# A change to a kernel

A Trainium2 kernel in raw Bass. Each change is traced through the code before it is run; then its result is given, and at the end why.

## The inputs

From the reference program:

~~~python
kernel_name = 'mk_seq_postln_d1_jaxref_r4_95c1f3'
~~~

The reference program's inputs, by name, type and shape:

~~~text
L0_attn_x: float32 [8, 1024, 256]
L0_attn_w_q: float32 [256, 256]
L0_attn_s_q: float32 []
L0_attn_b_q: float32 [256]
L0_attn_w_k: float32 [256, 256]
L0_attn_s_k: float32 []
L0_attn_b_k: float32 [256]
L0_attn_w_v: float32 [256, 256]
L0_attn_s_v: float32 []
L0_attn_b_v: float32 [256]
L0_attn_w_o: float32 [256, 256]
L0_attn_s_o: float32 []
L0_attn_b_o: float32 [256]
L0_ffn_w_gate: float32 [704, 256]
L0_ffn_w_up: float32 [704, 256]
L0_ffn_w_down: float32 [256, 704]
~~~

## The kernel

This version passes the check below. Parts that the changes do not touch are left out, as marked.

~~~python
import itertools
import math
from contextlib import ExitStack
from dataclasses import dataclass
from typing import Callable
import concourse.bass as bass
from concourse import mybir
F32 = mybir.dt.float32
F32R = mybir.dt.float32r
BF16 = mybir.dt.bfloat16
ALU = mybir.AluOpType
ACT = mybir.ActivationFunctionType
AX = mybir.AxisListType
P = 128
BANK = 512
NB, S, H = 8, 1024, 256
T = NB * S
NH, D = 16, 16
I = 704
BLK = 16
HC = H // P
GH = 4
NG = NH // GH
AV = 32
GP = GH // 2
HALF = P // 2
# ... lines 27 to 29 left out
DV = D + 1
NTILES = T // P
KR = SLOTS * D
KM = KR + 2
SCORE_ORDER = (1, 3, 0, 2)
ALONE_ORDER = (1, 0, 3, 2)
RING = 3
PR = 3
PAIRS = 3
LOADS = 16 * 4 * SLOTS
NGR = NB * NG
QH = S // BANK
SB = 16
MU = GH * (S // P)
AHEAD = 6
LEAD = 2 * AHEAD
# ... lines 46 to 52 stand in the diff
FLAT = STEP * 4.0 / 3.0
NUDGE = 1.0 - 2.0 ** -22
PRODUCTS = ((0, 0), (0, 1), (1, 0))
PROJECTED = ((0, 0), (1, 0), (0, 1))
MIDS = ((0.25, 0.5), (0.75, 0.5), (1.25, 0.5), (1.75, 0.5), (2.5, 1.0), (3.5, 1.0), (5.0, 2.0))
@dataclass
class Programs:
    sync: Callable
    gpsimd: Callable
    tensor: Callable
    scalar: Callable
    vector: Callable
class At:
    def __init__(self, r, k, unroll):
        self.r, self.k, self.u = r, k, unroll
    def plus(self, d):
        return At(self.r, self.k + d, self.u)
    def lin(self, a, c=0):
        return a * self.k + c if self.r is None else self.r * (a * self.u) + (a * self.k + c)
    def slot(self, n):
        return self.k % n
    def turn(self, n, a, c=0):
        if self.r is None:
            return a * (self.k // n) + c
        return self.r * (a * (self.u // n)) + (a * (self.k // n) + c)
    def ok(self, n):
        return self.r is not None or 0 <= self.k < n
def steps(eng, first, lo, hi, last, unroll):
    assert (hi - lo) % unroll == 0
    for k in range(first, lo):
        yield At(None, k, unroll)
    with eng.Fori(0, (hi - lo) // unroll, 1) as r:
        for j in range(unroll):
            yield At(r, lo + j, unroll)
    for k in range(hi, last):
        yield At(None, k, unroll)
def wait(eng, sem, n):
    if isinstance(n, int):
        if n > 0:
            eng.wait_ge(sem, n)
    else:
        assert n.min_val > 0
        eng.wait_ge(sem, n)
# ... lines 96 to 109 left out
class MaximaOut:
    def __init__(self, turned_rows, mrow, turned, parted, arrived):
        self.turned_rows, self.mrow, self.turned, self.parted, self.arrived = turned_rows, mrow, turned, parted, arrived
    def turn(self, nc, dve, negmax, i):
        wait(dve, self.parted, i.lin(2))
        nc.vector.transpose(self.turned_rows[:, :], negmax[:, i.slot(RING)]).then_inc(self.turned, 1)
    def part(self, nc, pool, i):
        pool.wait_ge(self.turned, i.lin(1, 1))
        wait(pool, self.arrived, i.lin(ARRIVED))
# ... lines 119 to 122 left out
    def into_stack(self, sp, qs, i):
        sp.wait_ge(self.parted, i.lin(2, 2))
        for part in range(2):
            rows = qs[KR + part:P:HALF, i.slot(RING)].bitcast(F32).rearrange("a j (t b q) -> a (j t) b q", b=P // BQ,
                                                                             q=BQ)
            for b in range(P // BQ):
                sp.dma_start(rows[:, :, b, :], self.mrow[b * BQ:(b + 1) * BQ, part].bitcast(F32)
                             ).then_inc(self.arrived, 16)
def build(nc, x, w_q, s_q, b_q, w_k, s_k, b_k, w_v, s_v, b_v, w_o, s_o, b_o, w_gate, w_up, w_down, out):
# ... lines 132 to 136 left out
    with ExitStack() as ctx:
        sb = lambda name, shape, dt=F32: ctx.enter_context(nc.sbuf_tensor(name, shape, dt))
        sem = lambda name: ctx.enter_context(nc.semaphore(name))
        local = lambda inner: lambda name, shape, dt=F32: inner.enter_context(nc.sbuf_tensor(name, shape, dt))
        ps = ctx.enter_context(nc.psum_tensor("ps", [P, 8, BANK], F32))
        ident = sb("ident", [P, P])
# ... lines 143 to 150 left out
        ks = sb("ks", [P, RING, GP, S], F32R)
# ... lines 152 to 155 left out
        craw = sb("craw", [P, QH, BANK])
        sums = sb("sums", [GH * SB, QH, BANK // SB])
        maxima_out = MaximaOut(turned_rows, mrow, sem("mrow_turned"), sem("mrow_parted"), sem("mrow_in"))
        qk_stored = [sem(f"qk_stored{j}") for j in range(2)]
        craw_ready = sem("craw_ready")
        craw_stored = [sem(f"craw_stored{j}") for j in range(QH)]
# ... lines 162 to 171 left out
        wt_psum = sem("wt_psum")
        wt_ready = sem("wt_ready")
        wt_split = sem("wt_split")
        scales_done = sem("scales_done")
        with ExitStack() as inner:
            sbi = local(inner)
            vals = sbi("vals", [P, NTILES, NH, DV])
            first = project(nc, sbi, sem, x_tok, (w_q, w_k, w_v, w_o), (s_q, s_k, s_v, s_o), (b_q, b_k, b_v, b_o),
                            (w_gate, w_up, w_down), amax_w, rcp_w, scales_done, qk_dram, vals, ps, ident, wT, s_all, b_col, b_row, numbers, weights_in, qk_consts_in,
                            vo_consts_in, qs, ks, stack_in, negmax, maxima_out, qk_stored, qk_float,
# ... lines 182 to 184 left out
        wguT = sb("wguT", [P, 2, HC, 2 * I], F32R)
        wdT = sb("wdT", [P, (I + P - 1) // P, H])
# ... lines 187 to 189 left out
        wd = sb("wd", [P, HC, I])
        third = feed(nc, sem, room, fq, buffers, x_tok, ctx_dram, rden_dram, out_tok, ps, ident, wT, s_all, b_row,
                     wguT, wd, wdT, wt_psum, wt_ready, wt_split, numbers, sums, craw_ready, craw_stored, rden_ready, rden_stored,
                     cin, xin, c_in, x_in)
        with ExitStack() as inner:
            second = attend(nc, local(inner), sem, room, qk_dram, vals, ctx_dram, rden_dram, ps, ident,
                            (w_gate, w_up, w_down), amax_w, rcp_w, scales_done, ffn_w_in, wguT, wdT, qs, ks, stack_in,
                            negmax, maxima_out, qk_stored, qk_float, v_ready, wt_ready, wt_split, craw, sums,
                            craw_ready, craw_stored, rden_ready, rden_stored, x_tok, cin, xin, c_in, x_in,
                            [fq[:, j * 4 * H:(j + 1) * 4 * H] for j in range(3)], wd, wt_psum, third)
        with nc.Block() as block:
            @block.sync
            def _(sp):
                first.sync(sp)
                second.sync(sp)
                third.sync(sp, range(TILES_RUN))
            @block.gpsimd
            def _(pool):
                first.gpsimd(pool)
                second.gpsimd(pool)
                third.gpsimd(pool, range(TILES_RUN))
            @block.tensor
            def _(pe):
                first.tensor(pe)
                second.tensor(pe)
                third.tensor(pe, range(FILL, TILES_RUN))
            @block.scalar
            def _(act):
                first.scalar(act)
                second.scalar(act)
                third.scalar(act, range(FILL, TILES_RUN))
            @block.vector
            def _(dve):
                first.vector(dve)
                second.vector(dve)
                third.vector(dve, range(FILL, TILES_RUN))
def project(nc, sb, sem, x_tok, ws, ss, bs, ffn_ws, amax_w, rcp_w, scales_done, qk_dram, vals, ps, ident, wT, s_all, b_col, b_row, numbers, weights_in,
            qk_consts_in, vo_consts_in, qs, ks, stack_in, negmax, maxima_out, qk_stored, qk_float, v_ready):
# ... lines 228 to 233 left out
    LAST = NTILES - S // P
    MX, QK, VV = 2, 4, 6
# ... lines 236 to 244 left out
    stage = sb("stage", [P, 8 * H])
# ... lines 246 to 278 left out
    def staged(job):
        if job == 2:
            return stage[:, 0:HC * I]
        return stage[0:I // 8, :]
    def chunks():
        return (At(None, k, 2) for k in range(NCH))
# ... lines 285 to 287 left out
    def sync(sp):
# ... lines 289 to 291 left out
        load_chunk(sp, At(None, 0, 2))
        load_weights(1)
        load_weights(2)
        load_chunk(sp, At(None, 1, 2))
        load_weights(3)
        def first_groups(i):
            for group, first in ((0, S // C), (1, TURN - 4)):
# ... lines 299 to 302 left out
                if first <= i.k < first + len(PARTS_Q):
                    for side, stack in enumerate((qs, ks)):
                        load_stack(sp, At(None, group, RING), side, i.k - first, qk_dram, stack, stack_in)
        def stage_weights(job):
            if job is None:
                return
            wait(sp, scales_done, 3 * job)
            src = (ffn_ws[2].rearrange("(c p) i -> p c i", p=P) if job == 2
                   else ffn_ws[job].rearrange("(j p) h -> p j h", p=I // 8))
            dst = staged(job).rearrange("p (c i) -> p c i", c=src.shape[1])
            sp.dma_start(dst, src).then_inc(stage_in, 16)
        for i in chunks():
            stage_weights(scale_job(i))
            first_groups(i)
            if i.k == TURN:
                maxima_out.into_stack(sp, qs, At(None, 0, RING))
# ... lines 319 to 324 left out
    def gpsimd(pool):
        nc.gpsimd.memset(ident[:, :], 0.0).then_inc(ident_zero, 1)
        pool.wait_ge(ident_zero, 1)
        nc.gpsimd.affine_select(out=ident[:, :], in_=ident[:, :], compare_op=ALU.not_equal, fill=1.0, base=0,
# ... lines 329 to 342 left out
        for half in range(2):
            top = half * HALF
            nc.gpsimd.memset(ks[top + P // 4:top + HALF, :, :, :].bitcast(F32), 1.0).then_inc(ones_ready, 1)
# ... lines 346 to 348 left out
        maxima_out.part(nc, pool, At(None, 0, RING))
    def tensor(pe):
        def weights_by_input(m):
# ... lines 352 to 354 left out
            for c in range(HC):
                for o in range(HC):
                    last = nc.tensor.transpose(ps[:, w_bank(m), c * H + o * P:c * H + (o + 1) * P],
                                               w_nat[:, m, o, c * P:(c + 1) * P], ident[:, :])
            last.then_inc(wT_psum, 1)
        def transpose_x(i):
            pe.wait_ge(x_in[i.slot(2)], i.turn(2, 16, 16))
            wait(pe, xT_ready, i.lin(1))
            for c in range(HC):
                for j in range(TJ):
                    last = nc.tensor.transpose(ps[:, c, j * P:(j + 1) * P],
                                               xin[:, i.slot(2), j, c * P:(c + 1) * P], ident[:, :])
            last.then_inc(xT_psum, 1)
        def max_unit(i, k):
# ... lines 369 to 374 left out
            wait(pe, max_read, u)
            for half in range(2):
                rows = slice(half * HALF, half * HALF + KR)
                last = nc.tensor.matmul(ps[:, MX + half, :], qs[rows, group, pair, t * P:(t + 1) * P],
                                        ks[rows, group, pair, bank * BANK:(bank + 1) * BANK],
                                        start=True, stop=True)
            last.then_inc(max_psum, 1)
        def queries_and_keys(i, m):
            wait(pe, qk_float, i.lin(4, m - 1))
            for n, (a, b) in enumerate(PROJECTED):
# ... lines 385 to 387 left out
                for c in range(HC):
                    last = nc.tensor.matmul(ps[:, QK + m % 2, :], wqk[:, a, m // 2, c, (m % 2) * P:(m % 2 + 1) * P],
                                            x_half[:, i.slot(2), c, :], start=n == 0 and c == 0,
                                            stop=n == len(PROJECTED) - 1 and c == HC - 1)
            last.then_inc(qk_psum, 1)
        def values(i, j):
            if j % 2 == 0:
                wait(pe, v_ready, i.lin(2, j // 2 - 1))
            for c in range(HC):
                last = nc.tensor.matmul(ps[:, VV + j // 2, (j % 2) * H:(j % 2 + 1) * H],
                                        xT[:, i.slot(2), c, j * P:(j + 1) * P], wT[:, 0, c, :],
                                        start=c == 0, stop=c == HC - 1)
            if j % 2 == 1:
                last.then_inc(v_psum, 1)
        pe.wait_ge(ident_ready, 1)
        weights_by_input(0)
        transpose_x(At(None, 0, 2))
        weights_by_input(1)
        weights_by_input(2)
        for i in chunks():
            if i.k == 1:
                weights_by_input(3)
            if 0 < i.k < NCH - 1:
                transpose_x(i.plus(1))
# ... lines 412 to 416 left out
            if i.k == 0:
                queries_and_keys(i, 1)
                transpose_x(i.plus(1))
# ... lines 420 to 438 left out
    def scalar(act):
        def copy_xT(i):
            act.wait_ge(xT_psum, i.lin(1, 1))
            if i.plus(2).ok(NCH):
                load_chunk(act, i.plus(2))
            wait(act, v_psum, i.lin(2, -2))
            nc.scalar.activation(xh[:, i.slot(2)], ps[:, 0:2, :], ACT.Copy).then_inc(xh_ready, 1)
            nc.scalar.activation(xT[:, i.slot(2)], ps[:, 0:2, :], ACT.Copy).then_inc(xT_ready, 1)
        def copy_weights(m):
            act.wait_ge(wT_psum, m + 1)
            dst = wqk[:, 0, m] if m < 2 else wT[:, m - 2]
            nc.scalar.activation(dst, ps[:, w_bank(m), :].rearrange("p (c o) -> p c o", c=HC),
                                 ACT.Copy).then_inc(wT_ready, 1)
        def copy_qk(i, m):
            act.wait_ge(qk_psum, i.lin(4, m + 1))
            wait(act, qk_split, i.lin(4, m - 1))
            nc.scalar.activation(qf[:, m % 2], ps[:, QK + m % 2, :], ACT.Identity,
                                 bias=b_col[:, m // 2, m % 2:m % 2 + 1],
                                 scale=s_all[:, m // 2:m // 2 + 1])
            nc.scalar.activation(parts[:, i.slot(2), m, 0], ps[:, QK + m % 2, :], ACT.Identity,
                                 bias=b_col[:, m // 2, m % 2:m % 2 + 1],
                                 scale=s_all[:, m // 2:m // 2 + 1]).then_inc(qk_float, 1)
        copy_weights(0)
        copy_xT(At(None, 0, 2))
        copy_weights(1)
        copy_weights(2)
        for i in chunks():
            if i.k == 1:
                copy_weights(3)
            if 0 < i.k < NCH - 1:
                copy_xT(i.plus(1))
            wait(act, qk_stored[i.slot(2)], i.turn(2, 64))
            if i.k == 0:
                act.wait_ge(qk_consts_in[0], 32)
            copy_qk(i, 0)
            copy_qk(i, 1)
            if i.k == 0:
                copy_xT(i.plus(1))
                act.wait_ge(qk_consts_in[1], 32)
            copy_qk(i, 2)
            copy_qk(i, 3)
    def vector(dve):
# ... lines 481 to 488 left out
        def whole_max(group, tiles, done):
            whole, first, second = (a.rearrange("p (h t) -> p h t", t=S // P)[:, :, 0:tiles]
                                    for a in (negmax[:, group], halfmax[:, group, 0], halfmax[:, group, 1]))
            dve.wait_ge(max_read, done)
            nc.vector.tensor_tensor(whole, first, second, ALU.min).then_inc(max_whole, 1)
# ... lines 494 to 519 left out
        def values(i, n):
            dve.wait_ge(v_psum, i.lin(2, n + 1))
            for j in (2 * n, 2 * n + 1):
                last = nc.vector.scalar_tensor_tensor(
# ... lines 524 to 527 left out
            last.then_inc(v_ready, 1)
        split_weights(0)
        split_x(At(None, 0, 2))
        split_weights(1)
        for i in chunks():
            if i.k == TURN:
                dve.wait_ge(max_whole, 1)
                maxima_out.turn(nc, dve, negmax, At(None, 0, RING))
            take_max(i, 0)
            if 0 < i.k < NCH - 1:
                split_x(i.plus(1))
# ... lines 539 to 541 left out
            if i.k == 0:
                split_x(i.plus(1))
                dve.wait_ge(vo_consts_in, 64)
                dve.wait_ge(wT_psum, 3)
            if i.k == NTILES // TJ - S // C:
# ... lines 547 to 555 left out
            weight_scales(scale_job(i.plus(-1)))
        whole_max(1, LEAD // GH, MU + LEAD)
    return Programs(sync, gpsimd, tensor, scalar, vector)
def ffn_weight_jobs(wgu, wd):
    np_ = wgu.shape[0]
    return [(wgu[:, 0].rearrange("p j (n e) -> p (j n) e", e=BLK), np_, 8 * H // BLK),
            (wgu[:, 1].rearrange("p j (n e) -> p (j n) e", e=BLK), np_, 8 * H // BLK),
            (wd[:, :, :].rearrange("p c (n e) -> p (c n) e", e=BLK), P, HC * I // BLK)]
def invert_sums(nc, dve, i, sums, craw_stored, rden_ready):
    for qh in range(QH):
        dve.wait_ge(craw_stored[qh], i.lin(32, 32))
    nc.vector.reciprocal(sums[:, :, :], sums[:, :, :]).then_inc(rden_ready, 1)
def store_rden(sp, i, rden_dram, sums, rden_ready, rden_stored):
    sp.wait_ge(rden_ready, i.lin(1, 1))
    n = i.lin(1)
    for qh in range(QH):
# ... lines 572 to 585 left out
def load_stack(eng, i, side, j, qk_dram, stack, stack_in):
# ... lines 587 to 589 left out
    for half in range(2):
        src = groups[part, bass.ds(i.lin(1), 1), half].rearrange("x d j n -> (x d) j n")
        at = half * HALF + j * D
        eng.dma_start(stack[at:at + D, n].bitcast(F32), src).then_inc(stack_in[n], 16)
def load_stacks(eng, i, qk_dram, qs, ks, stack_in):
    for side, stack in enumerate((qs, ks)):
        for j in range(len(PARTS_Q)):
            load_stack(eng, i, side, j, qk_dram, stack, stack_in)
def attend(nc, sb, sem, room, qk_dram, vals, ctx_dram, rden_dram, ps, ident, ffn_ws, amax_w, rcp_w,
           scales_done, ffn_w_in, wguT, wdT, qs, ks, stack_in, negmax, maxima_out, qk_stored, qk_float, v_ready, wt_ready, wt_split, craw, sums,
           craw_ready, craw_stored, rden_ready, rden_stored, x_tok, cin, xin, c_in, x_in, fq, wd,
           wt_psum, fill):
    KT = S // P
    ST = QH * KT
    SRING = 3
    MX, SC, PV = 0, 4, 7
    WB = I // 8
# ... lines 607 to 620 left out
    BARE = (NGR - 1) * ST - AHEAD
    BARE_BANKS = (0, 2, 3, 4)
    WT = 5
    PIECES = 4
    WEIGHTS_AT = 2 * (BARE + 1)
    FILL_PE = {(NGR - 1) * ST + 4: 1, (NGR - 1) * ST + 7: 2}
    FILL_ACT = {(NGR - 1) * ST + 6: (1, 1), (NGR - 1) * ST + 8: (2, 2), (NGR - 1) * ST + 11: (2, 1)}
# ... lines 628 to 641 left out
    def items():
        for g in range(1, NGR):
# ... lines 644 to 646 left out
    def groups():
        return (At(None, k, RING) for k in range(-1, NGR))
    def maxima(i, s):
        if s < ST - AHEAD:
            return i.plus(1), 2 * (s + AHEAD)
        return i.plus(2), 2 * (s - (ST - AHEAD))
    def sync(sp):
        projections_done(sp)
        def store(i, qh):
            sp.wait_ge(craw_ready, i.lin(QH, qh + 1))
# ... lines 657 to 659 left out
            if qh == 0:
                wait(sp, rden_stored, i.lin(16 * QH))
            sp.dma_start(sums[:, qh], craw[D:P:AV, qh, :].rearrange("h (s n) -> h s n", s=SB)
                         ).then_inc(craw_stored[qh], 16)
        for i in groups():
            if i.ok(NGR - 2):
                wait(sp, pv_done, i.lin(ST))
                load_stacks(sp, i.plus(2), qk_dram, qs, ks, stack_in)
            if i.k == 0:
                for j in range(2):
                    sp.dma_start(wgu[:, j], ffn_ws[j].rearrange("(j p) h -> p j h", p=WB)).then_inc(ffn_w_in[j], 16)
                sp.dma_start(wd[:, :, :], ffn_ws[2].rearrange("(c p) i -> p c i", p=P)).then_inc(ffn_w_in[2], 16)
            if i.plus(-1).ok(NGR):
                store_rden(sp, i.plus(-1), rden_dram, sums, rden_ready, rden_stored)
            if i.ok(NGR):
                store(i, 0)
            if i.ok(NGR - 1):
                maxima_out.into_stack(sp, qs, i.plus(1))
            if i.k == NGR - 3:
                for qh in range(QH):
                    sp.wait_ge(craw_stored[qh], 32 * (NGR - NG))
                sp.wait_ge(rden_stored, 16 * QH * (NGR - NG))
                sp.wait_ge(pv_done, ST * (NGR - NG))
                for n in range(0, 2 * (PAIRS - 1), 2):
                    load_context(sp, At(None, n, 2), ctx_dram, rden_dram, cin, c_in)
                    load_x(sp, At(None, n, 2), x_tok, xin, x_in)
            if i.ok(NGR):
                store(i, 1)
    def tensor(pe):
        def max_due(i, u):
            if u == 0:
                pe.wait_ge(stack_in[i.slot(RING)], i.turn(RING, LOADS, LOADS))
            wait(pe, max_read, item[i.k, u] - 1)
        def max_bank(i, u, bank):
            half, pair, t = max_tile_at(u)
            rows = slice(half * HALF, half * HALF + KR)
            return nc.tensor.matmul(ps[:, MX + 2 * (item[i.k, u] % 2) + bank, :],
                                    qs[rows, i.slot(RING), pair, t * P:(t + 1) * P],
                                    ks[rows, i.slot(RING), pair, bank * BANK:(bank + 1) * BANK],
                                    start=True, stop=True)
        def score_tile(i, s, n):
# ... lines 701 to 703 left out
            wait(pe, prob_ready, i.lin(ST * GH, scores_due(i, s, n)))
# ... lines 705 to 711 left out
            rows = slice(half * HALF, half * HALF + KM)
            nc.tensor.matmul(ps[:, score_bank(i, s, n), :],
                             ks[rows, slot, pair, kt * P:(kt + 1) * P],
                             qs[rows, slot, pair, qh * BANK:(qh + 1) * BANK],
                             start=True, stop=True).then_inc(score_psum, 1)
        def max_and_scores(j, u, ahead, first):
            if j is not None:
                max_due(j, u)
            for bank in range(QH):
                if j is not None:
                    last = max_bank(j, u, bank)
                    if bank == QH - 1:
                        last.then_inc(max_psum, 1)
                if ahead is not None:
                    score_tile(*ahead, first + bank)
        def values(i, s, half):
            qh, kt = divmod(s, KT)
            cols = slice(half * BANK // 2, (half + 1) * BANK // 2)
            if half == 0:
                pe.wait_ge(prob_ready, i.lin(ST * GH, (s + 1) * GH))
                if kt == 0:
                    wait(pe, craw_ready, i.lin(QH, qh))
                if i.k == 0 and s == 0:
                    pe.wait_ge(v_ready, 2 * (T // BANK))
            for h in range(GH):
                last = nc.tensor.matmul(ps[h * AV:h * AV + DV, PV, cols],
# ... lines 738 to 740 left out
            if half == 1:
                last.then_inc(pv_done, 1)
        def weights_across(n):
# ... lines 744 to 749 left out
            if piece == 0:
                wait(pe, wt_split, u)
            for j in (2 * piece, 2 * piece + 1):
                last = nc.tensor.transpose(ps[:, WT + j // 4, (j % 4) * WB:(j % 4 + 1) * WB],
                                           wgu[:, m, j, c * P:(c + 1) * P], ident[0:WB, 0:WB])
            if piece == PIECES - 1:
                last.then_inc(wt_psum, 1)
        for i in groups():
            for s in range(ST - 1 if i.k < 0 else 0, ST):
                ahead = (i.plus(1), 0) if s == ST - 1 else (i, s + 1)
                ahead = ahead if ahead[0].ok(NGR) else None
                j, u = maxima(i, s)
                j = j if j.ok(NGR) and i.k >= 0 else None
                max_and_scores(j, u, ahead, 0)
                before = (i, s - 1) if s else (i.plus(-1), ST - 1)
# ... lines 765 to 773 left out
                if before[0].ok(NGR):
                    values(*before, 0)
                max_and_scores(j, u + 1, ahead, 2)
                if before[0].ok(NGR):
                    values(*before, 1)
        for half in range(2):
            values(At(None, NGR - 1, RING), ST - 1, half)
    def scalar(act):
        def exps(i, s, tiles):
            wait(act, pv_done, i.lin(ST, s - (PR - 1)))
            for n in tiles:
                act.wait_ge(score_psum, i.lin(ST * GH, s * GH + n + 1))
                nc.scalar.activation(prob[:, prob_slot(i, s), score_order(i, s)[n], :],
                                     ps[:, score_bank(i, s, n), :],
                                     ACT.Exp, scale=float(D) ** -0.5).then_inc(prob_ready, 1)
        def copy_values(i, qh):
            act.wait_ge(pv_done, i.lin(ST, (qh + 1) * KT))
            wait(act, craw_stored[qh], i.lin(32))
            nc.scalar.activation(craw[:, qh], ps[:, PV, :], ACT.Copy).then_inc(craw_ready, 1)
        for i in groups():
            for s in range(ST):
                j, t = (i.plus(1), 0) if s == ST - 1 else (i, s + 1)
                before, qh = (i, s // KT - 1) if s else (i.plus(-1), QH - 1)
                if j.ok(NGR):
                    exps(j, t, range(0, GH - 1))
                if s % KT == 0 and before.ok(NGR):
                    copy_values(before, qh)
                if j.ok(NGR):
                    exps(j, t, range(GH - 1, GH))
                if number(i, s) in FILL_ACT:
                    k, lag = FILL_ACT[number(i, s)]
                    fill.scalar(act, [k], [lag])
        copy_values(At(None, NGR - 1, RING), QH - 1)
    def vector(dve):
        def weights_across(u):
            m, c = divmod(u, HC)
            dve.wait_ge(wt_psum, u + 1)
            across = ps[:, WT:WT + 2, 0:4 * WB]
            high, low = (wguT[:, part, c, m * I:(m + 1) * I].rearrange("p (b n) -> p b n", b=2)
                         for part in range(2))
            nc.vector.tensor_copy(high, across).then_inc(wt_ready, 1)
            dve.wait_ge(wt_ready, u + 1)
            nc.vector.tensor_tensor(low, across, high.bitcast(F32), ALU.subtract).then_inc(wt_split, 1)
        for i in groups():
            if i.k < 0:
                continue
            for s in range(ST):
                if i.k == NGR - 1 and s == 4:
                    for u in range(2 * HC):
                        weights_across(u)
                if s == 4 and i.plus(-1).ok(NGR):
                    invert_sums(nc, dve, i.plus(-1), sums, craw_stored, rden_ready)
                j, first = maxima(i, s)
                for u in (first, first + 1):
                    if j.ok(NGR):
# ... lines 829 to 833 left out
                    if s == ST - AHEAD and u == 0 and i.ok(NGR - 1):
                        dve.wait_ge(max_read, item[i.k + 1, MU - 1] + 1)
                        maxima_out.turn(nc, dve, negmax, i.plus(1))
        fill.vector(dve, range(FILL))
    def gpsimd(pool):
# ... lines 839 to 846 left out
        def next_maxima():
            maxima_out.part(nc, pool, At(None, group[0], RING))
# ... lines 849 to 854 left out
        for job, half in itertools.product(range(3), range(2)):
            w, np_, nb = ffn_weight_jobs(wgu, wd)[job]
            nb = nb // 2
            blocks = slice(half * nb, (half + 1) * nb)
# ... lines 859 to 874 left out
        while group[0] < NGR:
            next_maxima()
    return Programs(sync, gpsimd, tensor, scalar, vector)
def feed_buffers(sb):
    IC = (I + P - 1) // P
    NBX, NBH = H // BLK, I // BLK
    xb = sb("xb", [P, 2, H])
    ctxT = sb("ctxT", [P, 2, HC, P])
    stats = sb("stats", [P, 2, 6])
# ... lines 884 to 888 left out
    bend_of_h = sb("bend_of_h", [P, I])
    xm = sb("xm", [P, H], BF16)
    xqT = sb("xqT", [P, 2, HC, P], F32R)
    hs = sb("hs", [P, 2, 3, NBH])
    hm = sb("hm", [P, 2, I], BF16)
    hg = sb("hg", [P, I])
    hq = sb("hq", [P, I])
    hT = sb("hT", [P, IC, P])
    fin = sb("fin", [P, 2, H])
    return xb, ctxT, stats, mv, rstd, centre, xs, bend_of_x, bend_of_h, xm, xqT, hs, hm, hg, hq, hT, fin
def feed(nc, sem, room, first_room, buffers, x_tok, ctx_dram, rden_dram, out_tok, ps, ident, wT, s_all, b_row, wguT, wd, wdT,
# ... lines 900 to 907 stand in the diff
    def takes(room):
        taken = [0]
        def take(*shape):
            at = taken[0]
            taken[0] = at + math.prod(shape)
            part = room[:, at:taken[0]]
            return part if len(shape) == 1 else part.rearrange("p (a b) -> p a b", a=shape[0])
        return take
    take = takes(first_room)
    (xb, ctxT, stats, mv, rstd, centre, xs, bend_of_x, bend_of_h, xm, xqT, hs, hm, hg, hq, hT, fin) = buffers
    y = take(H)
    x1 = take(U, H)
    xn = take(H)
    xg = take(H)
    xq = take(H)
    take = takes(room)
    sg = take(I)
    h = take(I)
    hn = take(2, I)
# ... lines 927 to 936 stand in the diff
        return (At(None, k, U) for k in ks)
    def sync(sp, ks):
        def load(i):
            due(sp, "ctxT_ready", i.lin(1, 2 - 2 * PAIRS))
            load_context(sp, i, ctx_dram, rden_dram, cin, c_in)
            due(sp, "xb_ready", i.lin(1, 2 - 2 * PAIRS))
            load_x(sp, i, x_tok, xin, x_in)
        for i in each(ks):
            if i.k == RDEN_OUT:
                store_rden(sp, At(None, NGR - 1, U), rden_dram, sums, rden_ready, rden_stored)
            t = i.plus(2 * (PAIRS - 1))
            if i.k % 2 == 0 and t.ok(NT):
                load(t)
            if i.k == RDEN_DUE:
# ... lines 951 to 963 stand in the diff
            due(pe, "wo_used", t.lin(1))
            for c in range(HC):
                last = nc.tensor.matmul(ps[:, WO, 0:H], ctxT[:, t.slot(2), c, :], wT[:, 1, c, :],
                                        start=c == 0, stop=c == HC - 1)
            last.then_inc(sems["wo_psum"], 1)
        def gate_and_up(t):
            due(pe, "xqT_ready", t.lin(1, 1))
            due(pe, "h_made", t.lin(1))
            for n0 in range(0, 2 * I, BANK):
                n1 = min(n0 + BANK, 2 * I)
                for n, (a, b) in enumerate(PRODUCTS):
                    for c in range(HC):
                        last = nc.tensor.matmul(ps[:, GU + n0 // BANK, 0:n1 - n0], xqT[:, a, c, :],
                                                wguT[:, b, c, n0:n1], start=n == 0 and c == 0,
                                                stop=n == len(PRODUCTS) - 1 and c == HC - 1)
                if n0 < I <= n1:
                    last.then_inc(sems["gate_psum"], 1)
# ... lines 981 to 1018 stand in the diff
            order = ((3, x1_by_width), (1, output_projection), (6, down), (3, gate_and_up), (5, h_by_width))
            if i.k == FILL:
                pe.wait_ge(wt_split, 2 * HC)
                order = (order[1], order[0]) + order[2:]
            for lag, stage in order:
                if lag == 6 and 0 <= i.k - FILL < IC // 2:
# ... lines 1025 to 1031 stand in the diff
            link(nc.scalar.activation(centre[:, n, 1:2], centre[:, n, 0:1], ACT.Copy, scale=rstd[:, n, 1:2]))
            link.close()
        def output(t):
            due(act, "rstd2_ready", t.lin(1, 1))
            shift(t, 1, "shift2_chain")
            wait(act, stored[t.slot(2)], t.turn(2, 16))
            nc.scalar.activation(fin[:, t.slot(2)], z[:, t.slot(2)], ACT.Identity, bias=centre[:, 1, 1:2],
                                 scale=rstd[:, 1, 1:2]).then_inc(sems["fin_ready"], 1)
        def x1_normal(t):
            due(act, "rstd1_ready", t.lin(1, 1))
            shift(t, 0, "shift1_chain")
            due(act, "z_used", t.lin(1, 1 - U))
            nc.scalar.activation(x1[:, t.slot(U)], y[:, :], ACT.Identity, bias=centre[:, 0, 1:2],
                                 scale=rstd[:, 0, 1:2]).then_inc(sems["x1_ready"], 1)
        def silu(t):
            due(act, "gate_psum", t.lin(1, 1))
            due(act, "h_made", t.lin(1))
            gate = ps[:, GU:GU + 3, :].rearrange("p b n -> p (b n)")[:, 0:I]
# ... lines 1050 to 1062 stand in the diff
            nc.scalar.activation(bend_of_x[:, :], xn[:, :], ACT.Square,
                                 scale=BEND).then_inc(sems["xbend_ready"], 1)
            due(act, "xbend_ready", t.lin(1, 1))
            due(act, "xgrid_ready", t.lin(1))
            nc.scalar.activation(xm[:, :], bend_of_x[:, :], ACT.Identity,
                                 bias=numbers[:, 3:4]).then_inc(sems["xm_ready"], 1)
        def bend_h(t):
            n = t.slot(2)
            due(act, "hn_ready", t.lin(1, 1))
            nc.scalar.activation(bend_of_h[:, :], hn[:, n], ACT.Square,
                                 scale=BEND).then_inc(sems["hbend_ready"], 1)
            due(act, "hbend_ready", t.lin(1, 1))
            due(act, "hgrid_ready", t.lin(1, -1))
            nc.scalar.activation(hm[:, n], bend_of_h[:, :], ACT.Identity,
# ... lines 1077 to 1096 stand in the diff
                if lag == 3 and stage is copy_xqT and 0 <= i.k - FILL < IC // 2:
                    copy_wd(i.k - FILL)
    def vector(dve, ks):
        by = lambda a: a.rearrange("p (n e) -> p n e", e=BLK)
        class Grid:
            def __init__(self, t, chain, src, blocks, norm, magic):
                self.t, self.chain, self.src, self.blocks, self.norm, self.magic = (
                    t, sems[chain], src, blocks, norm, magic)
            def after(self, n):
                dve.wait_ge(self.chain, self.t.lin(3, n))
            def top(self):
# ... lines 1108 to 1117 left out
                nc.vector.reciprocal(self.blocks[:, 2], self.blocks[:, 1]).then_inc(self.chain, 1)
            def divide(self):
                self.after(3)
                n = self.blocks.shape[2]
                return nc.vector.scalar_tensor_tensor(
                    out=by(self.norm), in0=by(self.src), scalar=NUDGE,
                    in1=self.blocks[:, 2].unsqueeze(2).to_broadcast([P, n, BLK]), op0=ALU.mult,
                    op1=ALU.mult)
            def add(self, bent):
                due(dve, bent, self.t.lin(1, 1))
                return nc.vector.tensor_tensor(self.norm, self.norm, self.magic, ALU.add)
# ... lines 1129 to 1136 stand in the diff
            if on4:
                due(dve, "h_made", t4.lin(1, 1))
                due(dve, "hq_ready", t4.lin(1, -1))
                gh.top()
            if on2:
                due(dve, "x1_ready", t2.lin(1, 1))
# ... lines 1143 to 1149 stand in the diff
                gh.scale()
            if on2:
                due(dve, "xq_ready", t2.lin(1))
                gx.scale()
            if on4:
                gh.invert()
            if on2:
                gx.invert()
                gx.divide().then_inc(sems["xn_ready"], 1)
            if on4:
                gh.divide().then_inc(sems["hn_ready"], 1)
            if on1:
                due(dve, "wo_psum", t1.lin(1, 1))
                due(dve, "xb_ready", t1.lin(1, 1))
                due(dve, "x1_ready", t1.lin(1))
                nc.vector.scalar_tensor_tensor(out=y[:, :], in0=ps[:, WO, 0:H], scalar=s_all[:, 3:4],
                                               in1=xb[:, t1.slot(2)], op0=ALU.mult,
                                               op1=ALU.add).then_inc(sems["wo_used"], 1)
                due(dve, "wo_used", t1.lin(1, 1))
                nc.vector.bn_stats(stats[:, 0], y[:, :]).then_inc(sems["stats1_ready"], 1)
            if on2:
                gx.add("xm_ready").then_inc(sems["xsum_ready"], 1)
            if on1:
                due(dve, "stats1_ready", t1.lin(1, 1))
                due(dve, "rstd1_ready", t1.lin(1))
                nc.vector.bn_aggr(mv[:, 0], stats[:, 0]).then_inc(sems["mv1_ready"], 1)
            if on2:
# ... lines 1177 to 1200 stand in the diff
            link = Chain(pool, sems[chain], 1, t)
            link(nc.gpsimd.tensor_tensor(rstd[:, n, 0:1], mv[:, n, 1:2], numbers[:, 0:1], ALU.add))
            nc.gpsimd.tensor_tensor(rstd[:, n, 1:2], rstd[:, n, 0:1], numbers[:, 1:2],
                                    ALU.pow).then_inc(sems[name], 1)
            link.close()
        for i in each(ks):
            if i.ok(NT):
                n = i.slot(2)
                pair, half = (i.k // 2) % PAIRS, i.k % 2
                pool.wait_ge(c_in[pair], i.turn(2 * PAIRS, 32 * HC, 32 * HC))
# ... lines 1211 to 1214 left out
            if i.ok(NT):
# ... lines 1216 to 1219 left out
            t = i.plus(-1)
            if t.ok(NT):
# ... lines 1222 to 1224 left out
            t = i.plus(-2)
            if t.ok(NT):
                due(pool, "xgrid_ready", t.lin(1, 1))
                due(pool, "xt_psum", t.lin(1))
                nc.gpsimd.tensor_tensor(xq[:, :].rearrange("p (n e) -> p n e", e=BLK),
                                        xg[:, :].rearrange("p (n e) -> p n e", e=BLK),
                                        xs[:, 1].unsqueeze(2).to_broadcast([P, NBX, BLK]),
                                        ALU.mult).then_inc(sems["xq_ready"], 1)
            t = i.plus(-4)
            if t.ok(NT):
                due(pool, "hsum_ready", t.lin(1, 1))
                nc.gpsimd.tensor_tensor(hg[:, :], hn[:, t.slot(2)], hm[:, t.slot(2)],
                                        ALU.subtract).then_inc(sems["hgrid_ready"], 1)
                due(pool, "hgrid_ready", t.lin(1, 1))
                wait(pool, sems["hT_psum"], t.lin(2))
                nc.gpsimd.tensor_tensor(hq[:, :].rearrange("p (n e) -> p n e", e=BLK),
# ... lines 1241 to 1247 stand in the diff
                power(t, 1, "pow2_chain", "rstd2_ready")
    return Programs(sync, gpsimd, tensor, scalar, vector)
_INS = ["x", "w_q", "s_q", "b_q", "w_k", "s_k", "b_k", "w_v", "s_v", "b_v", "w_o", "s_o", "b_o"]
def kernel(**inputs):
    import numpy as _np
    import concourse.bacc as _bacc
    from concourse import mybir as _mybir
    from concourse.bass_utils import run_bass_kernel_spmd as _run
    names = ["L0_attn_" + n for n in _INS] + ["L0_ffn_w_gate", "L0_ffn_w_up", "L0_ffn_w_down"]
    nc = _bacc.Bacc("TRN2", target_bir_lowering=False, num_devices=1)
# ... lines 1258 to 1268 left out
~~~

## The check

Each version is built for the chip and then run in the instruction-level simulator with its race detector on. The run must end, and the outputs must be finite and agree with the reference within bounds. A version can fail by a data race, a semaphore race, a deadlock, NaN or inf, wrong values, a read of memory that it has not written, or a refusal by the build. The simulator fills memory that was never written with NaN and refuses most reads of bytes that still belong to an earlier tile.

## Change 1, to the kernel above

~~~diff
--- before.py
+++ after.py
@@ -46,7 +46,7 @@
 BQ = 32
 ARRIVED = 16 * 2 * (P // BQ)
 FILL = 3
-TILES_RUN = NTILES + 7
+TILES_RUN = NTILES + 8
 EPS = 1e-5
 STEP = 2.0 ** 22
 BEND = (STEP / 6.0) ** 0.5
@@ -900,8 +900,8 @@
          wt_psum, wt_ready, wt_split, numbers, sums, craw_ready, craw_stored, rden_ready, rden_stored, cin, xin, c_in, x_in):
     NT = T // P
     IC = (I + P - 1) // P
-    DN, WO, HT, GU, XT = 0, 1, 2, 4, 7
-    U = 6
+    DN, WO, HT, GU = (0, 7), 1, 2, 4
+    U = 7
     NBX, NBH = H // BLK, I // BLK
     RDEN_IN, RDEN_OUT = 6, 8
     RDEN_DUE = NT - S // P - 2 * PAIRS
@@ -927,10 +927,11 @@
     z = take(2, H)
     names = ("xb_ready ctxT_ready wo_psum wo_used mv1_ready rstd1_ready "
              "x1_ready xsum_ready xgrid_ready xq_ready xt_psum xqT_high xqT_ready xn_ready xm_ready xbend_ready hn_ready hm_ready hbend_ready gate_psum up_psum silu_ready h_made "
-             "hsum_ready hgrid_ready hq_ready hT_psum hT_ready dn_psum z_used mv2_ready rstd2_ready fin_ready "
+             "hsum_ready hgrid_ready hq_ready hT_psum hT_ready dn_read dn_psum z_used mv2_ready rstd2_ready fin_ready "
              "stats1_ready stats2_ready gx_chain gh_chain pow1_chain pow2_chain shift1_chain shift2_chain").split()
     sems = {name: sem(name) for name in names}
     stored = [sem(f"stored{j}") for j in range(2)]
+    x_across = ps[:, HT + 1, H:2 * H]
     def due(eng, name, n):
         wait(eng, sems[name], min(n, NT) if isinstance(n, int) else n)
     def each(ks):
@@ -951,13 +952,19 @@
                 for qh in range(QH):
                     sp.wait_ge(craw_stored[qh], 32 * NGR)
                 sp.wait_ge(rden_stored, 16 * QH * NGR)
-            t = i.plus(-7)
+            t = i.plus(-8)
             if t.ok(NT):
                 due(sp, "fin_ready", t.lin(1, 1))
                 sp.dma_start(out_tok[bass.ds(t.lin(P), P), :], fin[:, t.slot(2)]
                              ).then_inc(stored[t.slot(2)], 16)
         for j in range(2):
             sp.wait_ge(stored[j], 16 * (NT // 2))
+    def part_of(t, c):
+        return slice(0, P) if c < IC - 1 else slice(t.slot(2) * HALF, (t.slot(2) + 1) * HALF)
+    def across(t, c):
+        if c < IC - 1:
+            return slice(0, P), slice(c * P, (c + 1) * P)
+        return slice(0, part_of(t, c).stop), slice(I - part_of(t, c).stop, I)
     def tensor(pe, ks):
         def output_projection(t):
             due(pe, "ctxT_ready", t.lin(1, 1))
@@ -981,38 +988,46 @@
             last.then_inc(sems["up_psum"], 1)
         def h_by_width(t):
             due(pe, "hq_ready", t.lin(1, 1))
-            for c in range(IC):
-                rows = min(P, I - c * P)
-                last = nc.tensor.transpose(ps[0:rows, HT + c // 4, (c % 4) * P:(c % 4 + 1) * P],
-                                           hq[:, c * P:c * P + rows], ident[:, :])
+            for c in (4, 5, 0, 1, 2, 3):
+                rows, columns = across(t, c)
+                last = nc.tensor.transpose(ps[rows, HT + c // 4, (c % 4) * P:(c % 4 + 1) * P],
+                                           hq[:, columns], ident[:, :])
                 if c in (3, IC - 1):
                     last.then_inc(sems["hT_psum"], 1)
         def wd_across(n):
             pe.wait_ge(wt_ready, 2 * HC + n)
             for c in (2 * n, 2 * n + 1):
-                rows = min(P, I - c * P)
-                for o in range(HC):
-                    last = nc.tensor.transpose(ps[0:rows, DN, (c % 2) * H + o * P:(c % 2) * H + (o + 1) * P],
-                                               wd[:, o, c * P:c * P + rows], ident[:, :])
+                for tile in range(1 if c < IC - 1 else 2):
+                    rows, columns = across(At(None, tile, U), c)
+                    if tile == 1:
+                        pe.wait_ge(craw_ready, QH * NGR)
+                    for o in range(HC):
+                        last = nc.tensor.transpose(
+                            ps[rows, DN[tile], (c % 2) * H + o * P:(c % 2) * H + (o + 1) * P],
+                            wd[:, o, columns], ident[:, :])
             last.then_inc(wt_psum, 1)
         def down(t):
-            due(pe, "z_used", t.lin(1))
+            due(pe, "z_used", t.lin(1, -1))
             if t.k == 0:
                 pe.wait_ge(wt_ready, 2 * HC + IC // 2)
-            for c in range(IC):
-                if c in (0, 4):
-                    pe.wait_ge(sems["hT_ready"], t.lin(2, 1 + c // 4))
-                rows = min(P, I - c * P)
-                last = nc.tensor.matmul(ps[:, DN, 0:H], hT[0:rows, c, :], wdT[0:rows, c, :],
-                                        start=c == 0, stop=c == IC - 1)
-            last.then_inc(sems["dn_psum"], 1)
+            for c in (4, 0, 1, 2, 3):
+                if c in (4, 0):
+                    pe.wait_ge(sems["hT_ready"], t.lin(2, 1 if c == 4 else 2))
+                last = nc.tensor.matmul(ps[:, DN[t.slot(2)], 0:H], hT[:, c, :], wdT[:, c, :],
+                                        start=c == 4, stop=False)
+            last.then_inc(sems["dn_read"], 1)
+            if t.slot(2) == 0:
+                return
+            for tile in (t.plus(-1), t):
+                rows = part_of(tile, IC - 1)
+                nc.tensor.matmul(ps[:, DN[tile.slot(2)], 0:H], hT[rows, IC - 1, :], wdT[rows, IC - 1, :],
+                                 start=False, stop=True).then_inc(sems["dn_psum"], 1)
         def x1_by_width(t):
             due(pe, "xq_ready", t.lin(1, 1))
             due(pe, "xqT_ready", t.lin(1))
-            if t.k == 0:
-                pe.wait_ge(craw_ready, QH * NGR)
+            wait(pe, sems["hT_ready"], min(t.lin(2, 1 - 2 * 3), 2 * NT))
             for c in range(HC):
-                last = nc.tensor.transpose(ps[:, XT, c * P:(c + 1) * P], xq[:, c * P:(c + 1) * P],
+                last = nc.tensor.transpose(x_across[:, c * P:(c + 1) * P], xq[:, c * P:(c + 1) * P],
                                            ident[:, :])
             last.then_inc(sems["xt_psum"], 1)
         for i in each(ks):
@@ -1025,7 +1040,7 @@
                     wd_across(i.k - FILL)
                 if i.plus(-lag).ok(NT):
                     stage(i.plus(-lag))
-    def scalar(act, ks, lags=range(8)):
+    def scalar(act, ks, lags=range(9)):
         def shift(t, n, chain):
             link = Chain(act, sems[chain], 2, t)
             link(nc.scalar.activation(centre[:, n, 0:1], mv[:, n, 0:1], ACT.Copy, scale=-1.0))
@@ -1050,13 +1065,15 @@
             nc.scalar.activation(sg[:, :], gate, ACT.Silu).then_inc(sems["silu_ready"], 1)
         def copy_hT(t):
             act.wait_ge(sems["hT_psum"], t.lin(2, 1))
-            due(act, "dn_psum", t.lin(1))
-            nc.scalar.activation(hT[:, 0:4, :].rearrange("p c n -> p (c n)"), ps[:, HT, :],
+            due(act, "dn_read", t.lin(1))
+            if t.slot(2) == 0:
+                due(act, "dn_psum", t.lin(1))
+            rows = part_of(t, IC - 1)
+            nc.scalar.activation(hT[:, 4, :], ps[:, HT + 1, 0:P], ACT.Copy)
+            nc.scalar.activation(hT[rows, 5, :], ps[rows, HT + 1, P:2 * P],
                                  ACT.Copy).then_inc(sems["hT_ready"], 1)
             act.wait_ge(sems["hT_psum"], t.lin(2, 2))
-            rows = I % P
-            nc.scalar.activation(hT[:, 4, :], ps[:, HT + 1, 0:P], ACT.Copy)
-            nc.scalar.activation(hT[0:rows, 5, :], ps[0:rows, HT + 1, P:2 * P],
+            nc.scalar.activation(hT[:, 0:4, :].rearrange("p c n -> p (c n)"), ps[:, HT, :],
                                  ACT.Copy).then_inc(sems["hT_ready"], 1)
         def bend_x(t):
             due(act, "xn_ready", t.lin(1, 1))
@@ -1077,20 +1094,19 @@
                                  bias=numbers[:, 3:4]).then_inc(sems["hm_ready"], 1)
         def copy_wd(n):
             act.wait_ge(wt_psum, 2 * HC + n + 1)
-            full = 2 if (2 * n + 2) * P <= I else 1
-            last = nc.scalar.activation(wdT[:, 2 * n:2 * n + full, :],
-                                        ps[:, DN, 0:full * H].rearrange("p (c o) -> p c o", o=H), ACT.Copy)
-            if full == 1:
-                rows = I - (2 * n + 1) * P
-                last = nc.scalar.activation(wdT[0:rows, 2 * n + 1, :], ps[0:rows, DN, H:2 * H], ACT.Copy)
+            last = nc.scalar.activation(wdT[:, 2 * n:2 * n + 2, :],
+                                        ps[:, DN[0], 0:2 * H].rearrange("p (c o) -> p c o", o=H), ACT.Copy)
+            if 2 * n + 2 == IC:
+                rows = part_of(At(None, 1, U), IC - 1)
+                last = nc.scalar.activation(wdT[rows, IC - 1, :], ps[rows, DN[1], H:2 * H], ACT.Copy)
             last.then_inc(wt_ready, 1)
         def copy_xqT(t):
             due(act, "xt_psum", t.lin(1, 1))
             due(act, "up_psum", t.lin(1))
-            nc.scalar.activation(xqT[:, 0].rearrange("p c n -> p (c n)"), ps[:, XT, 0:H],
+            nc.scalar.activation(xqT[:, 0].rearrange("p c n -> p (c n)"), x_across,
                                  ACT.Copy).then_inc(sems["xqT_high"], 1)
         for i in each(ks):
-            for lag, stage in ((3, copy_xqT), (7, output), (2, bend_x), (4, bend_h), (3, silu), (5, copy_hT),
+            for lag, stage in ((3, copy_xqT), (8, output), (2, bend_x), (4, bend_h), (3, silu), (5, copy_hT),
                                (1, x1_normal)):
                 if lag in lags and i.plus(-lag).ok(NT):
                     stage(i.plus(-lag))
@@ -1129,8 +1145,8 @@
         for i in each(ks):
             if i.k == RDEN_IN:
                 invert_sums(nc, dve, At(None, NGR - 1, U), sums, craw_stored, rden_ready)
-            t1, t2, t3, t4, t6 = (i.plus(-lag) for lag in (1, 2, 3, 4, 6))
-            on1, on2, on3, on4, on6 = (t.ok(NT) for t in (t1, t2, t3, t4, t6))
+            t1, t2, t3, t4, t7 = (i.plus(-lag) for lag in (1, 2, 3, 4, 7))
+            on1, on2, on3, on4, on7 = (t.ok(NT) for t in (t1, t2, t3, t4, t7))
             gx = Grid(t2, "gx_chain", x1[:, t2.slot(U)], xs, xn[:, :], xm[:, :])
             n4 = t4.slot(2)
             gh = Grid(t4, "gh_chain", h[:, :], hs[:, n4], hn[:, n4], hm[:, n4])
@@ -1143,7 +1159,7 @@
                 gx.top()
             if on3:
                 due(dve, "xqT_high", t3.lin(1, 1))
-                nc.vector.tensor_tensor(xqT[:, 1].rearrange("p c n -> p (c n)"), ps[:, XT, 0:H],
+                nc.vector.tensor_tensor(xqT[:, 1].rearrange("p c n -> p (c n)"), x_across,
                                         xqT[:, 0].rearrange("p c n -> p (c n)").bitcast(F32),
                                         ALU.subtract).then_inc(sems["xqT_ready"], 1)
             if on4:
@@ -1177,24 +1193,24 @@
                 due(dve, "xsum_ready", t2.lin(1, 1))
                 nc.vector.tensor_tensor(xg[:, :], xn[:, :], xm[:, :],
                                         ALU.subtract).then_inc(sems["xgrid_ready"], 1)
-            if on6:
-                due(dve, "dn_psum", t6.lin(1, 1))
-                due(dve, "fin_ready", t6.lin(1, -1))
-                nc.vector.tensor_tensor(z[:, t6.slot(2)], ps[:, DN, 0:H], x1[:, t6.slot(U)],
+            if on7:
+                due(dve, "dn_psum", t7.lin(1, 1))
+                due(dve, "fin_ready", t7.lin(1, -1))
+                nc.vector.tensor_tensor(z[:, t7.slot(2)], ps[:, DN[t7.slot(2)], 0:H], x1[:, t7.slot(U)],
                                         ALU.add).then_inc(sems["z_used"], 1)
             if on4:
                 gh.add("hm_ready").then_inc(sems["hsum_ready"], 1)
-            if on6:
-                due(dve, "z_used", t6.lin(1, 1))
-                nc.vector.bn_stats(stats[:, 1], z[:, t6.slot(2)]).then_inc(sems["stats2_ready"], 1)
+            if on7:
+                due(dve, "z_used", t7.lin(1, 1))
+                nc.vector.bn_stats(stats[:, 1], z[:, t7.slot(2)]).then_inc(sems["stats2_ready"], 1)
             if on3:
                 due(dve, "silu_ready", t3.lin(1, 1))
                 due(dve, "up_psum", t3.lin(1, 1))
                 up = ps[:, GU:GU + 3, :].rearrange("p b n -> p (b n)")[:, I:2 * I]
                 nc.vector.tensor_tensor(h[:, :], sg[:, :], up, ALU.mult).then_inc(sems["h_made"], 1)
-            if on6:
-                due(dve, "stats2_ready", t6.lin(1, 1))
-                due(dve, "fin_ready", t6.lin(1))
+            if on7:
+                due(dve, "stats2_ready", t7.lin(1, 1))
+                due(dve, "fin_ready", t7.lin(1))
                 nc.vector.bn_aggr(mv[:, 1], stats[:, 1]).then_inc(sems["mv2_ready"], 1)
     def gpsimd(pool, ks):
         def power(t, n, chain, name):
@@ -1241,7 +1257,7 @@
                                         hg[:, :].rearrange("p (n e) -> p n e", e=BLK),
                                         hs[:, t.slot(2), 1].unsqueeze(2).to_broadcast([P, NBH, BLK]),
                                         ALU.mult).then_inc(sems["hq_ready"], 1)
-            t = i.plus(-6)
+            t = i.plus(-7)
             if t.ok(NT):
                 due(pool, "mv2_ready", t.lin(1, 1))
                 due(pool, "fin_ready", t.lin(1))
~~~

### Trace

1. Hunks in order.
- `TILES_RUN` goes from 71 to 72.
- `DN` becomes banks (0, 7), `XT` disappears, `U` becomes 7.
- New semaphore `dn_read`. New view `x_across` = bank 3, columns 256:512.
- Output DMA lag 7 to 8. Helpers `part_of` and `across`.
- `h_by_width`: order 4,5,0..3. `wd_across`: chunk 5 twice, banks 0 and 7.
- `down`: alternating banks, chunk 5 of two tiles run together.
- `x1_by_width`: bank 3, wait on `craw_ready` replaced by one on `hT_ready`.
- ACT: `copy_hT`, `copy_wd`, `copy_xqT`, `output` lag 8. DVE: z at lag 7. Pool: `power` at lag 7.

2. Shapes. IC = 6 and I = 704. For an even tile, `across(t,5)` gives rows 0:64 and columns 640:704. For an odd tile it gives rows 0:128 and columns 576:704, so partitions 64:128 hold 640:704. `part_of` picks 64:128 there. `wdT[64:128,5]` comes from bank 7 rows 64:128, again columns 640:704. Both halves contract the right 64 values, and chunk 4 stays 512:640.

3. Space. `first_room` now needs y 1 + x1 7 + xn, xg, xq 3 = 11H = 2816 floats. `fq[:, j * 4 * H:(j + 1) * 4 * H] for j in range(3)` reaches 12H, so it fits. The whole semaphore list is not printed, but one more name is small.

4. Does the lost `craw_ready` wait expose bank 3 at i=3? Bank 3 is in `BARE_BANKS`, hence read by ACT exps. Before third.tensor starts at FILL, PE has run `values(At(None, NGR - 1, RING), ST - 1, half)`, whose half 0 waits for `prob_ready` at ST*GH for the last group, which is the total. Every score read has completed. Bank 7 was the one needing `craw_ready`, and the first new bank 7 write in `wd_across(2)` at i=5 waits `QH * NGR`. Both are ordered. The reuse of bank 3 between maxima and scores rests on lines left out and is unchanged.

5. Bank 3 in steady state, step i. `x1_by_width(i-3)` waits `hT_ready` at 2(t-3)+1. With t=i-3 this is the first increment of tile i-6, the last tile whose `h_by_width` ran. `copy_hT` now reads bank 3 before that first increment, so the count matches. At t=3 (i=6) it is 1; at t=63 it is 121. For t<3 there was no earlier transpose from `h_by_width`.
Conversely, `h_by_width(i-5)` follows `gate_and_up(i-3)`, which waits `xqT_ready` t+1, so ACT and DVE have both read `x_across`. It also follows `down(i-6)`, which waited `hT_ready` 2t+2, so tile i-6 is out of banks 2 and 3. The DVE read of `x_across` waits `xqT_high`, and ACT's next bank 3 read waits for `hT_psum`, after `xqT_ready`. No two engines meet in bank 3. In the drain, when x1 and gate stop at t=63, the `hT_ready` waits in `down` remain.

6. `hT_psum` counts. Chunk 5 is second in the new order and increments first; chunk 3 is last. `copy_hT` waits 2t+1, reads bank 3, then 2t+2, reads bank 2. `down` waits 2t+1 for chunk 4 and 2t+2 for chunk 0. They agree.

7. `hT` overwrite. `copy_hT(t)` waits `dn_read` ≥ t, so chunks 0..4 of tile t-1 are consumed. The half for chunk 5: t=2 writes 0:64, used by tile 0 in the tail of `down(1)`; the even branch waits `dn_psum` ≥ 2. t=3 writes 64:128, used by tile 1 in the same tail and covered by that earlier ACT wait. t=62 waits 62, t=63 is like 3. Closed by `if t.slot(2) == 0: due(act, "dn_psum", t.lin(1))`.

8. Accumulators. `down(0)` starts bank 0 and returns; `down(1)` starts bank 7 and then adds chunk 5 to banks 0 and 7. No other start hits bank 0 or 7 in between, so partial sums live. The row tiles 0:64 and 64:128 may overlap, and the Trainium skill's PSUM page forbids different row tiles in one bank at once; here they target different banks. `down(2)` waits `z_used` ≥ 1 (tile 0 read), `down(3)` ≥ 2 (tile 1). Each bank's former tile is t-2, so -1 is exact. NT=64 is even, so tile 62 is finished by `down(63)`.

9. Could the pairing deadlock? DVE z(i-7) waits `dn_psum` i-6; for even i-7, `down(i-6)` in PE step i supplies it. That needs `hT_ready` from ACT step i-1 and `z_used` i-7 (tiles to i-8) from DVE step i-1. ACT `copy_hT(i-5)` needs `down(i-6)`, which precedes `h_by_width(i-5)` in the same PE step. `output(i-8)` needs pool step i-1. DVE `fin_ready` i-7 for `bn_aggr` needs `output(i-8)`, which waits nothing later. `x1_normal(i-1)` waits `z_used` i-7, tiles to i-8, DVE step i-1. No cycle appears. The last step i=71 handles t=63 for output and store.

10. `wd_across` and `copy_wd`. For n=2, `copy_wd` reads bank 0 columns 256:512 on all 128 partitions, while chunk 5 wrote only 0:64. Is 64:128 unwritten? `wd_across(1)` wrote chunk 3 there on all partitions, so it is stale but finite. The second activation overwrites `wdT[64:128, 5]` from bank 7. These two ACT writes overlap with no semaphore between them. The Trainium skill's PSUM page calls the ScalarE queue strict FIFO; neither instruction reads the other's output, so this is write after write only, not the stale-read case. How the detector treats it is not stated; an in-order engine leaves the second value. `down(0)` waits `2 * HC + IC // 2`, after both.

11. x1 slots: tile t reuses the slot of t-7, and `due(act, "z_used", t.lin(1, 1 - U))` = t-6 covers it. z at lag 7 reads `slot(U)` before that. `fin` and `z` keep two slots, with their waits shifted along with the lag. `mv[:, 1]` is guarded by `fin_ready` t. ACT `lags=range(9)` includes 8.

12. Weighing. No certain fault was found. The riskiest new access is the transpose into bank 3 beside `hT`, closed by the `hT_ready` wait of 2(t-3)+1 and by `xqT_ready` before `h_by_width`. The remaining doubt is the overlapping ACT writes to `wdT`, where a strict detector would report a race. The forecast is a pass.

Verdict before the run: it passes the check (chance of passing: 82 in 100).

### Result

The version failed with a data race.

~~~text
RaceCondition: Single-core race (core 0)
WRITE(wdT) without proper synchronization with prior op WRITE(wdT) which is Activation instruction #2318, but this WRITE is only synchronized with Activation instructions through #2315.
Prior Instruction I-24937 : ACT Activation wait:S[wt_psum]>=7 out=[dt.float32@wdT_set+1024:[[1536, 128], [1, 512]]] in=[dt.float32@ps_set:[[4096, 128], [1, 512]], 0, 1, 0] func=ActivationFunctionType.Copy 
Current Instruction I-24938 : ACT Activation out=[dt.float32@wdT_set+99584:[[1536, 64], [1, 256]]] in=[dt.float32@ps_set+265984:[[4096, 64], [1, 256]], 0, 1, 0] func=ActivationFunctionType.Copy  update:S[wt_ready]++1
~~~

## Trying a fix

Step 10 found it. Offset 1024 is chunk 4 of `wdT`, and 512 columns include chunk 5 on every partition; 99584 = 64*1536 + 1280 is chunk 5 on 64:128, written again. Disjoint copies need no wait between them and drop the stale bank 0 read.

~~~diff
--- before.py
+++ after.py
@@ -1095,9 +1095,11 @@
         def copy_wd(n):
             act.wait_ge(wt_psum, 2 * HC + n + 1)
-            last = nc.scalar.activation(wdT[:, 2 * n:2 * n + 2, :],
-                                        ps[:, DN[0], 0:2 * H].rearrange("p (c o) -> p c o", o=H), ACT.Copy)
-            if 2 * n + 2 == IC:
-                rows = part_of(At(None, 1, U), IC - 1)
-                last = nc.scalar.activation(wdT[rows, IC - 1, :], ps[rows, DN[1], H:2 * H], ACT.Copy)
+            full = 2 if 2 * n + 2 < IC else 1
+            last = nc.scalar.activation(wdT[:, 2 * n:2 * n + full, :],
+                                        ps[:, DN[0], 0:full * H].rearrange("p (c o) -> p c o", o=H), ACT.Copy)
+            if full == 1:
+                for tile in range(2):
+                    rows = part_of(At(None, tile, U), IC - 1)
+                    last = nc.scalar.activation(wdT[rows, IC - 1, :], ps[rows, DN[tile], H:2 * H], ACT.Copy)
             last.then_inc(wt_ready, 1)
         def copy_xqT(t):
~~~

For n = 2 the three copies write chunk 4, chunk 5 on 0:64 and chunk 5 on 64:128, which share no bytes. The last still raises `wt_ready` once, so every count stands, and no buffer grows. The paired accumulation in `down` and the halves of `hT` first run after this point and could hide a second fault, but their waits recount correctly. A pass is likely. Chance of passing: 86 in 100.

The patched version passed the check.

The pass confirms that writing disjoint pieces of `wdT` removes the race, and that the paired `down` and the split `hT` behind it also meet the check; the patched version was not run on a chip. The patch cures the fault: it adds no wait, gives up no part of the change, and splits one wide copy so that three copies run at n = 2. The printed lines show no second place to mend.

## Why change 1 failed

The rule comes from the message: when both are ACT instructions, a second write to the same bytes still needs synchronization with the first. Before the change, with `full` = 1, the first copy wrote chunk 4 and the second wrote rows 0:64 of chunk 5, so no wait was needed. The change widened the first write over the second.

Harm on a chip is unclear, since the version ran only in the simulator. The Trainium skill's PSUM page calls ScalarE's queue strict FIFO, and its ScalarE page says that back-to-back ACTIVATEs overlap.

The trace in hindsight. Step 10 went wrong. It found the exact pair, "These two ACT writes overlap with no semaphore between them", and then set the point aside with "an in-order engine leaves the second value". That takes issue order for completion order. Step 12 rightly said that a strict detector would report a race, but still forecast a pass.

The printed check runs a race detector, and the kernel puts semaphore waits even between dependent instructions of one engine, as in `due(act, "xbend_ready", t.lin(1, 1))` after the Square on ACT.

Steps 5 to 8, with the `hT_ready` values 1 and 121 and the `dn_psum` pairing, hold on a recount, and the patched version's pass agrees with them.

To carry over. When a change widens one copy or adds another into the same SBUF tensor on one engine, intersect its output range with those of the earlier writes that no wait or explicit drain has yet ordered before it; an overlap that neither a semaphore wait, directly or through another engine, nor an explicit drain orders is a race for this checker, and strict FIFO issue does not close it.
